# A change to a kernel

A Trainium2 kernel in raw Bass. Each change is traced through the code before it is run; then its result is given, and at the end why.

## The inputs

From the reference program:

~~~python
kernel_name = 'mk_xattn_seq_d4_seqx_r4_80d237'
~~~

The reference program's inputs, by name, type and shape:

~~~text
x: float32 [4, 512, 512]
ctx_2048: float32 [4, 512, 512]
mask_Bx1xSxS2_ff0: float32 [4, 1, 512, 512]
mask_1x1xSxS2_fc1: float32 [1, 1, 512, 512]
mask_Bx1xSxS2_ff1: float32 [4, 1, 512, 512]
L0_xattn_Wq: float32 [512, 512]
L0_xattn_bq: float32 [512]
L0_xattn_Wk: float32 [512, 128]
L0_xattn_bk: float32 [128]
L0_xattn_Wv: float32 [512, 128]
L0_xattn_bv: float32 [128]
L0_xattn_Wo: float32 [512, 512]
L0_xattn_bo: float32 [512]
L0_xattn_gamma: float32 [512]
L0_xattn_beta: float32 [512]
L1_xattn_ln1_s: float32 [512]
L1_xattn_ln1_b: float32 [512]
L1_xattn_w_qkv: float32 [512, 1536]
L1_xattn_b_qkv: float32 [1536]
L1_xattn_w_ao: float32 [512, 512]
L1_xattn_b_ao: float32 [512]
L1_xattn_ln2_s: float32 [512]
L1_xattn_ln2_b: float32 [512]
L1_xattn_w_q: float32 [512, 512]
L1_xattn_b_q: float32 [512]
L1_xattn_w_kv: float32 [512, 1024]
L1_xattn_b_kv: float32 [1024]
L1_xattn_w_co: float32 [512, 512]
L1_xattn_b_co: float32 [512]
L1_xattn_ln3_s: float32 [512]
L1_xattn_ln3_b: float32 [512]
L1_xattn_w1: float32 [512, 2048]
L1_xattn_b1: float32 [2048]
L1_xattn_w2: float32 [2048, 512]
L1_xattn_b2: float32 [512]
L2_xattn_ln1_w: float32 [512]
L2_xattn_ln1_b: float32 [512]
L2_xattn_ln2_w: float32 [512]
L2_xattn_ln2_b: float32 [512]
L2_xattn_maa_x: float32 [512]
L2_xattn_maa_w1: float32 [512, 160]
L2_xattn_maa_w2: float32 [5, 32, 512]
L2_xattn_maa_stack: float32 [1, 5, 512]
L2_xattn_time_decay: float32 [512]
L2_xattn_td_w1: float32 [512, 64]
L2_xattn_td_w2: float32 [64, 512]
L2_xattn_u: float32 [32, 16, 1]
L2_xattn_Wr: float32 [512, 512]
L2_xattn_Wk: float32 [512, 512]
L2_xattn_Wv: float32 [512, 512]
L2_xattn_Wg: float32 [512, 512]
L2_xattn_Wo: float32 [512, 512]
L2_xattn_gn_w: float32 [512]
L2_xattn_gn_b: float32 [512]
L2_xattn_ffn_maa_k: float32 [512]
L2_xattn_ffn_maa_r: float32 [512]
L2_xattn_Wfk: float32 [512, 512]
L2_xattn_Wfr: float32 [512, 512]
L2_xattn_Wfv: float32 [512, 512]
L3_xattn_ln1_w: float32 [512]
L3_xattn_ln1_b: float32 [512]
L3_xattn_ln2_w: float32 [512]
L3_xattn_ln2_b: float32 [512]
L3_xattn_maa_x: float32 [512]
L3_xattn_maa_w1: float32 [512, 160]
L3_xattn_maa_w2: float32 [5, 32, 512]
L3_xattn_maa_stack: float32 [5, 512]
L3_xattn_time_decay: float32 [512]
L3_xattn_decay_w1: float32 [512, 64]
L3_xattn_decay_w2: float32 [64, 512]
L3_xattn_faaaa: float32 [32, 16]
L3_xattn_Wr: float32 [512, 512]
L3_xattn_Wk: float32 [512, 512]
L3_xattn_Wv: float32 [512, 512]
L3_xattn_Wg: float32 [512, 512]
L3_xattn_Wo: float32 [512, 512]
L3_xattn_gn_w: float32 [512]
L3_xattn_gn_b: float32 [512]
L3_xattn_ffn_maa_k: float32 [512]
L3_xattn_ffn_maa_r: float32 [512]
L3_xattn_ffn_Wk: float32 [512, 512]
L3_xattn_ffn_Wr: float32 [512, 512]
L3_xattn_ffn_Wv: float32 [512, 512]
~~~

## The kernel

This version passes the check below. Parts that the changes do not touch are left out, as marked.

~~~python
from contextlib import ExitStack
import concourse.bass as bass
from concourse import mybir
F32 = mybir.dt.float32
F32R = mybir.dt.float32r
ALU = mybir.AluOpType
ACT = mybir.ActivationFunctionType
AX = mybir.AxisListType
P = 128
B, L, H = 4, 512, 512
C = H // P
FFN = 4
WSLOTS = 3
RING = 3
RING0 = 4
OBANK = 7
LAG = 2
PSLOTS = LAG + 1
VECTORS = ['bq0', 'bk0', 'ln1_s', 'ln1_b', 'bq1', 'bk1', 'ln2_s', 'ln2_b', 'bq2', 'bk2', 'ln3_s', 'ln3_b',
           'b1_0', 'b1_1', 'b1_2', 'b1_3']
RWKV_VECTORS = ['ln1_w', 'ln1_b', 'ln2_w', 'ln2_b', 'maa_x', 'maa_k', 'maa_w', 'maa_v', 'maa_r', 'maa_g',
                'decay', 'u', 'gn_w', 'gn_b', 'ffn_k', 'ffn_r']
for _layer in (2, 3):
    VECTORS += [f'{n}_{_layer}' for n in RWKV_VECTORS]
COL = {n: C * k for k, n in enumerate(VECTORS)}
ROWS = {0: ['bv', 'bo', 'gamma', 'beta'], 1: ['bv', 'b_ao', 'bv2', 'b_co', 'b2']}
NROWS = 4
BLOCKS = ['kv0', 'q0', 'o0', 'q1', 'k1', 'v1', 'o1', 'k2', 'v2', 'q2', 'o2',
          'up_0', 'up_1', 'down_0', 'up_2', 'down_1', 'up_3', 'down_2', 'down_3']
for _layer in (2, 3):
    BLOCKS += [f'{n}_{_layer}' for n in ('small', 'k', 'r', 'v', 'g', 'o', 'fk', 'fr', 'fv')]
SMALL_MAA, SMALL_TD1, SMALL_TD2 = 0, C * 160, C * 224
HEADS = 8
HS = 16
BLOCK = 8
NB = L // BLOCK
class Signal:
    def __init__(self, sem, known):
        self.sem, self.count, self.known, self.marks = sem, 0, known, {}
    def reach(self, *label):
        self.count += 1
        assert label not in self.marks, label
        self.marks[label] = self.count
        return self.sem, 1
    def when(self, *label):
        return self.sem, (self.known[label] if self.known is not None else 1)
class Ring:
    def __init__(self, known):
        self.labels, self.known = [], known
    def take(self, *label):
        self.labels.append(label)
        n = len(self.labels) - 1
        return RING0 + n % RING, self.labels[n - RING] if n >= RING else None
    def bank(self, *label):
        return RING0 + (self.known[label] if self.known is not None else 0) % RING
SIGNALS = ['tile_ready', 'scores_ready', 'context_ready', 'mlp_ready', 'fresh_ready',
           'act_emptied', 'dve_emptied', 'exp_done', 'act_done', 'scores_taken', 'dve_done', 'inverse_done',
           'pool_done', 'normalised']
LOADS = ['x_in', 'xT_in', 'ctx_in', 'rows_in', 'mask0_in', 'mask1_in', 'mask2_in', 's0_in', 'mixers_in', 'stack0', 'stack1', 'x_stored']
def build(nc, a, known, samples=B):
    base = -(-nc.sbuf_base // 32) * 32
    top = nc.sbuf_usable_end
    def place(name, shape, offset, dt=F32):
        n = 1
        for s in shape[1:]:
            n *= s
        assert base + offset + 4 * n <= top, (name, offset + 4 * n)
        return nc.alloc_sbuf_tensor_at(name, shape, dt, offset=base + offset), offset + -(-4 * n // 32) * 32
    at = 0
    x, at = place('x', [P, C, H], at)
    ctxT, at = place('ctxT', [P, C, L], at)
    wring, at = place('wring', [P, WSLOTS, C * H], at)
    maskA, at = place('maskA', [P, C, L], at)
    maskB, at = place('maskB', [P, C, L], at)
    neg, at = place('neg', [P, C, L], at)
    khi0, _ = place('khi0', [P, L], at - 4 * C * L, F32R)
# ... lines 77 to 82 stand in the diff
    masks, at = place('masks', [P, 16], at)
    stats, at = place('stats', [P, C, 6], at)
    moments, at = place('moments', [P, C, 2], at)
    rstd, at = place('rstd', [P, C], at)
    varep, at = place('varep', [P, C], at)
    minus_half, at = place('minus_half', [P, 32], at)
    top_common = at
    rows, at = place('rows', [P, NROWS, H], at)
    srcT, at = place('srcT', [P, C, L], at)
    v1, at = place('v1', [P, C, H], at)
    v0, _ = place('v0', [P, C, 8, 32], at - 8192)
    oT, at = place('oT', [P, C, L], at)
    probs, at = place('probs', [P, PSLOTS, C, L], at)
    xn, _ = place('xn', [P, C, H], at - 4 * PSLOTS * C * L)
    pT, at = place('pT', [P, 4, C, L], at)
    hidden, _ = place('hidden', [P, C, L], at - 4 * (4 + PSLOTS - 1) * C * L)
    hidden_hi, _ = place('hidden_hi', [P, 2, C, L], at - 4 * 4 * C * L, F32R)
    hidden_lo, _ = place('hidden_lo', [P, 2, C, L], at - 4 * 2 * C * L, F32R)
    mlp_w, _ = place('mlp_w', [P, 2, 2, C * H], at, F32R)
    qstack, at = place('qstack', [96, 2, 4, L], at, F32R)
    kstack, at = place('kstack', [96, 2, 4, L], at, F32R)
    split, at = place('split', [P, 2, L], at)
    hi, at = place('hi', [P, 4, L], at, F32R)
    lo, at = place('lo', [P, 4, L], at, F32R)
    row_max, at = place('row_max', [P, PSLOTS, C], at)
    row_sum, at = place('row_sum', [P, PSLOTS, C], at)
    row_inv, at = place('row_inv', [P, PSLOTS, C], at)
    at = top_common
    xa, at = place('xa', [P, C, L + 1], at)
    sx, at = place('sx', [P, C, L], at)
    mix, at = place('mix', [P, 4, C, L], at)
    xn2, _ = place('xn2', [P, C, H], at - 16 * C * L)
    low_z = at
    ffn_w, at = place('ffn_w', [P, 2, 2, C * H], at, F32R)
    low_act = at
    act_hi, at = place('act_hi', [P, 3, C, L], at, F32R)
    act_lo, _ = place('act_lo', [P, 4, C, L], low_z - 16 * C * L, F32R)
    zstack, over = place('zstack', [96, 5, L], low_z, F32R)
    tdh, over = place('tdh', [64, L], over)
    decay, over = place('decay', [P, C, L], low_z + 8 * C * H)
    kT, over = place('kT', [P, 2, L], over)
    rT, over = place('rT', [P, 2, L], over)
    assert over <= low_act
    z, over = place('z', [32, 2, L], low_act)
    pairs, over = place('pairs', [P, NB, 2, HS], low_act)
    other, over = place('other', [P, 4, 256], over)
    fresh, over = place('fresh', [P, NB, HS], over)
    assert over <= low_act + 8 * C * L
    mixers3, _ = place('mixers3', [96, 5 * H], at)
    w2, at = place('w2', [P, C, L // 2], at)
    w4, at = place('w4', [P, C, L // 4], at)
    w8, at = place('w8', [P, C, L // 8], at)
    vT, at = place('vT', [P, 2, L], at)
    mix_w3, over = place('mix_w3', [96, 5 * H], at, F32R)
    v_blocks, at = place('v_blocks', [P, C, 4, 2, 4, HS], at)
    k_tok, at = place('k_tok', [P, C, P], at)
    assert over <= at
    hvar, at = place('hvar', [P, C, HEADS], at)
    hroot, at = place('hroot', [P, C, HEADS], at)
    hinv, at = place('hinv', [P, C, HEADS], at)
    rk1, at = place('rk1', [P, L // 2], at)
    s0, at = place('s0', [P, C, HS], at)
    s0c, at = place('s0c', [P, C, HS], at)
    smean, at = place('smean', [P, C], at)
    mixers2, _ = place('mixers2', [96, 5 * H], low_z - 12 * C * L)
    mix_w2, over = place('mix_w2', [96, 5 * H], at, F32R)
    yT, at = place('yT', [P, L], at)
    sqT, at = place('sqT', [P, L], at)
    rstd_j, at = place('rstd_j', [P, C, HEADS, HS], at)
    gT, at = place('gT', [P, C, L], at)
# ... lines 153 to 158 left out
    yn, _ = place('yn', [P, C, L], top_common)
# ... lines 160 to 163 left out
    recT, _ = place('recT', [P, C, L], low_z - 16 * C * L)
    with ExitStack() as stack:
        ps = stack.enter_context(nc.psum_tensor('ps', [P, 8, 512], F32))
# ... lines 167 to 169 left out
        by_parity = [{n: stack.enter_context(nc.semaphore(f'{n}_{p}')) for n in SIGNALS + LOADS if n not in KEPT} for p in range(2)]
# ... lines 171 to 176 left out
        act_done, dve_done, pool_done = S['act_done'], S['dve_done'], S['pool_done']
        def col(name, c):
            return cols[:, COL[name] + c:COL[name] + c + 1]
        with nc.Block() as block:
            @block.sync
            def _(sp):
                sp.dma_start(cols[:, :], a['cols']).then_inc(setup_in, 16)
                sp.dma_start(ident[:, :], a['ident']).then_inc(setup_in, 16)
# ... lines 185 to 188 left out
        with nc.Block() as block:
            @block.gpsimd
            def _(pool):
# ... lines 192 to 196 left out
            def _(dve):
# ... lines 198 to 233 left out
        for l in (2, 3):
            SPLIT |= {f'{n}_{l}': (ffn_w, k) for k, n in enumerate(('o', 'fk', 'fr', 'fv'))}
# ... lines 236 to 246 left out
        def act_w(act, name, *first):
            buf, k = SPLIT[name]
            w_wait(act, name)
            if k >= 2:
                order = MLP_ORDER if buf is mlp_w else [f'{n}_{name[-1]}' for n in ('o', 'fk', 'fr', 'fv')]
# ... lines 252 to 266 left out
        def three(w, src):
            return ((w[0], src[0]), (w[1], src[0]), (w[0], src[1]))
        def to_T3(pe, tile, name, src, oc, fin, ready=None):
            for fc in range(C):
                if ready is not None:
                    ready(fc)
                for k, (w, x_) in enumerate(three(w_parts(name), src)):
                    m = nc.tensor.matmul(tile, w[:, fc * H + oc * P:fc * H + (oc + 1) * P], x_[:, fc, :],
                                         start=(fc == 0 and k == 0), stop=(fc == C - 1 and k == 2))
            m.then_inc(*fin)
        def to_N3(pe, tile, name, src, tc, fin=None, ready=None, begins=True, ends=True):
            for fc in range(C):
                if ready is not None:
                    ready(fc)
                for k, (w, x_) in enumerate(three(w_parts(name), src)):
                    m = nc.tensor.matmul(tile, x_[:, fc, tc * P:(tc + 1) * P], w[:, fc * H:(fc + 1) * H],
                                         start=(begins and fc == 0 and k == 0), stop=(ends and fc == C - 1 and k == 2))
            if fin is not None:
                m.then_inc(*fin)
            return m
        def to_T(pe, tile, w, src, oc, base_=0, fin=None, fcs=range(C), ready=None):
            for fc in fcs:
                if ready is not None:
                    ready(fc)
                m = nc.tensor.matmul(tile, w[:, base_ + fc * H + oc * P:base_ + fc * H + (oc + 1) * P],
                                     src[:, fc, :], start=(fc == 0), stop=(fc == C - 1))
            if C - 1 in fcs:
                m.then_inc(*fin)
        def to_N(pe, tile, w, src, tc, n=H, base_=0, fin=None, ready=None):
            for fc in range(C):
                if ready is not None:
                    ready(fc)
                m = nc.tensor.matmul(tile[:, 0:n], src[:, fc, tc * P:(tc + 1) * P],
                                     w[:, fc * H + base_:fc * H + base_ + n], start=(fc == 0), stop=(fc == C - 1))
            m.then_inc(*fin)
        def dve_stats(dve, tag, tc):
            nc.vector.bn_stats(stats[:, tc, :], x[:, tc, :]).then_inc(*dve_done.reach('stats', tag, tc))
            dve.wait_ge(*dve_done.when('stats', tag, tc))
            nc.vector.bn_aggr(moments[:, tc, :], stats[:, tc, :]).then_inc(*dve_done.reach('moments', tag, tc))
        def dve_normalise(dve, tag, tc, out):
            dve.wait_ge(*pool_done.when('rstd', tag, tc))
            nc.vector.tensor_scalar(out[:, tc, :], x[:, tc, :], moments[:, tc, 0:1], rstd[:, tc:tc + 1],
                                    ALU.subtract, ALU.mult).then_inc(*dve_done.reach('xn', tag, tc))
        def dve_norm(dve, tag, out, before, after=None):
            for tc in range(C + 1):
                if tc < C:
                    before(tc)
                    dve_stats(dve, tag, tc)
                if tc > 0:
                    dve_normalise(dve, tag, tc - 1, out)
                    if after is not None:
                        after(tc - 1)
        def pool_norm(pool, tag, eps, tiles=range(C)):
            for tc in tiles:
                pool.wait_ge(*dve_done.when('moments', tag, tc))
                nc.gpsimd.tensor_scalar(varep[:, tc:tc + 1], moments[:, tc, 1:2], 1.0, eps, ALU.mult, ALU.add)\
                    .then_inc(*pool_done.reach('varep', tag, tc))
# ... lines 324 to 340 stand in the diff
            for c in chunks:
                act.wait_ge(*tile_ready.when('lnT', tag, c))
                nc.scalar.activation(out[:, c, shift:shift + L], ps[:, ring.bank('lnT', tag, c), :], ACT.Identity,
                                     bias=col(bcol, c), scale=col(wcol, c)).then_inc(*act_emptied.reach('lnT', tag, c))
                if parts:
                    act.wait_ge(*act_emptied.when('lnT', tag, c))
                    nc.scalar.activation(hi[:, c, :], out[:, c, :], ACT.Copy).then_inc(*act_done.reach('srcT_hi', c))
        class Attention:
            def __init__(self, tag, hd, groups, vcols, vblk, voff, qblk, kblk, koff, src, oblk, bq, bk, scale, mask, rowbv, rowbo):
                self.tag, self.hd, self.groups, self.vcols = tag, hd, groups, vcols
                self.vblk, self.voff, self.qblk, self.kblk, self.koff = vblk, voff, qblk, kblk, koff
                self.src, self.oblk, self.bq, self.bk, self.scale, self.mask = src, oblk, bq, bk, scale, mask
                self.kt = 3 * hd
                self.rowbv, self.rowbo = rowbv, rowbo
                self.shared = groups == 8
                self.heads = 4 * groups
                self.owner = 'adad' if self.shared else 'aaaa'
            def qi(self, g):
                return g if self.shared else g % 2
            def ki(self, g):
                return 2 + g % 2
            def parts(self, kind, g):
                if kind == 'k' and self.shared:
                    return khi0[:, :], klo0[:, :]
                idx = self.qi(g) if kind == 'q' else self.ki(g)
                return hi[:, idx, :], lo[:, idx, :]
        cross_src = ctxT
        A0 = Attention(0, 16, 8, 128, 'kv0', 128, 'q0', 'kv0', 0, cross_src, 'o0', 0, 'bk0', 0.25, maskA, 0, 1)
        A1 = Attention(1, 32, 4, 512, 'v1', 0, 'q1', 'k1', 0, srcT, 'o1', 1, 'bk1', 32.0 ** -0.5, maskB, 0, 1)
        A2 = Attention(2, 32, 4, 512, 'v2', 0, 'q2', 'k2', 0, cross_src, 'o2', 2, 'bk2', 32.0 ** -0.5, maskA, 2, 3)
        def pe_q(pe, A, g, fcs=range(C), tile=None, ready=None):
            tile = take(pe, 'q', A.tag, g) if tile is None else tile
            to_T(pe, tile, weights(A.qblk), srcT, g, fcs=fcs, ready=ready, fin=tile_ready.reach('q', A.tag, g) if C - 1 in fcs else None)
            return tile
        def pe_k(pe, A, g, fcs=range(C), tile=None, ready=None):
            label = ('k', A.tag) if A.shared else ('k', A.tag, g)
            tile = take(pe, *label) if tile is None else tile
            to_T(pe, tile, weights(A.kblk), A.src, 0 if A.shared else g, base_=A.koff, fcs=fcs, ready=ready,
                 fin=tile_ready.reach(*label) if C - 1 in fcs else None)
            return tile
        def pe_values(pe, A, tiles=range(C)):
            w_wait(pe, A.vblk)
            for tc in tiles:
                to_N(pe, take(pe, 'v', A.tag, tc), weights(A.vblk), A.src, tc, n=A.vcols, base_=A.voff,
                     fin=tile_ready.reach('v', A.tag, tc))
        def pe_queries(pe, A, chunks=None):
            w_wait(pe, A.qblk)
            if A.tag == 0:
                pe.wait_ge(sems['xT_in'], 16)
            for g in (range(4 if A.shared else 2) if chunks is None else chunks):
                pe_q(pe, A, g, ready=(lambda fc: pe.wait_ge(*act_emptied.when('lnT', f'ln{A.tag}', fc))) if A.tag > 0 and g == 0 else None)
        def pe_attention(pe, A):
            t = A.tag
            if t == 0:
                w_wait(pe, A.kblk)
                pe.wait_ge(sems['ctx_in'], 16)
                pe_k(pe, A, 0)
                pe_queries(pe, A, (0,))
                pe_values(pe, A)
                pe_queries(pe, A, (1, 2, 3))
            if t == 1:
                pe_queries(pe, A, (0,))
                w_wait(pe, A.kblk)
                pe_k(pe, A, 0)
                pe_queries(pe, A, (1,))
                pe_k(pe, A, 1)
                pe_values(pe, A)
            if t == 2:
                pe_queries(pe, A)
                pe_values(pe, A, (2, 3))
            part = None
            for n in range(A.heads + LAG + 1):
                g, i = divmod(n, 4)
                m = n - LAG
# ... lines 415 to 420 stand in the diff
                    pair = (2 * half, 2 * half + 1)
                    if n < A.heads and not (A.shared and half == 1):
                        for qc in (range(C) if A.shared else pair):
                            if n >= 1:
                                if A.shared:
                                    pe.wait_ge(*S['scores_taken'].when(t, n - 1, qc))
                                else:
                                    pe.wait_ge(*dve_done.when('sm', t, n - 1, qc))
                            nc.tensor.matmul(ps[:, qc, :], qstack[0:A.kt, g % 2, i, qc * P:(qc + 1) * P],
                                             kstack[0:A.kt, g % 2, 0 if A.shared else i, :], start=True, stop=True)\
                                .then_inc(*S['scores_ready'].reach(t, n, qc))
                    for kc in pair:
                        if m >= 0 and mi == 0 and vg >= 0:
                            if kc == 0:
                                if first and vg > 0:
                                    pe.wait_ge(*act_done.when('context', t, (vg // 2 if A.shared else vg) - 1))
                                if vg == 0:
                                    for tc in range(C):
                                        pe.wait_ge(*dve_emptied.when('v', t, tc))
                            for h in range(4):
                                evac_wait(pe, ('pT', t, 4 * vg + h, kc))
                            for h in range(4):
                                lhs = v0[:, kc, vg, :] if A.shared else v1[:, kc, (4 * vg + h) * 32:(4 * vg + h + 1) * 32]
                                ins = nc.tensor.matmul(ps[32 * h:32 * h + 32, OBANK, :], lhs, pT[:, h, kc, :],
                                                       start=(kc == 0 and first), stop=(kc == C - 1 and final))
                            ins.then_inc(*S['context_ready'].reach(t, vg, kc))
                    if 0 <= m < A.heads:
                        for kc in pair:
                            tile = take(pe, 'pT', t, m, kc)
                            for qc in range(C):
                                if kc == 0:
                                    pe.wait_ge(*S['normalised'].when(t, m, qc))
                                ins = nc.tensor.transpose(tile[:, qc * P:(qc + 1) * P],
                                                          probs[:, m % PSLOTS, qc, kc * P:(kc + 1) * P], ident[:, :])
                            ins.then_inc(*tile_ready.reach('pT', t, m, kc))
                    if not A.shared and g + 2 < A.groups and i < 2:
                        part = (pe_q, pe_k)[i](pe, A, g + 2, fcs=(2 * half, 2 * half + 1), tile=None if half == 0 else part)
            w_wait(pe, A.oblk)
            for tc in range(C):
                to_N(pe, take(pe, 'out', t, tc), weights(A.oblk), oT, tc, fin=tile_ready.reach('out', t, tc),
                     ready=(lambda fc: pe.wait_ge(*act_done.when('context', t, fc))) if tc == 0 else None)
        stack_counts = {}
        def stack_total(A, g):
            return stack_counts[(A.tag, g)]
        totals = [0, 0]
        for A in (A0, A1, A2):
            for g in range(A.groups):
                totals[g % 2] += 16 * (15 if A.shared else 24)
                stack_counts[(A.tag, g)] = totals[g % 2]
        def sp_stack(sp, A, g, kinds='qk'):
            t, s = A.tag, sems[f'stack{g % 2}']
            def copy(out, in_):
                return sp.dma_start(out.bitcast(F32), in_.bitcast(F32))
            if g >= 2:
                sp.wait_ge(*S['scores_ready'].when(t, 4 * (g - 2) + 3, C - 1))
            elif t > 0:
                sp.wait_ge(*S['scores_ready'].when(t - 1, (31 if t == 1 else 15), C - 1))
# ... lines 478 to 517 left out
        def act_attention(act, A):
# ... lines 519 to 541 left out
            for n in range(A.heads + LAG + 1):
                g, i = divmod(n, 4)
                m = n - LAG
                if m >= 5 and (m - 1) % 4 == 0 and (not A.shared or (m // 4) % 2 == 0):
# ... lines 546 to 548 left out
                    nc.scalar.activation(oT[:, c, :], ps[:, OBANK, :], ACT.Copy).then_inc(*act_done.reach('context', t, c))
                for step in (('x0', 'e0', 'x1', 'e2', 'x2', 'x3') if A.shared else ('e0', 'e1', 'x0', 'x1', 'e2', 'e3', 'x2', 'x3', 's')):
# ... lines 551 to 558 left out
            nc.scalar.activation(oT[:, c, :], ps[:, OBANK, :], ACT.Copy).then_inc(*act_done.reach('context', t, c))
# ... lines 560 to 654 left out
                g, i = divmod(n - 1, 4)
                if not A.shared and g + 2 < A.groups:
                    if i == 1:
                        pool_split(pool, A, 'q', g + 2)
                    if i == 2:
                        pool_split(pool, A, 'k', g + 2)
                for qc in range(C):
                    pool.wait_ge(*S['inverse_done'].when(t, n - 1, qc // 2))
                    p = probs[:, (n - 1) % PSLOTS, qc, :]
                    nc.gpsimd.tensor_scalar(p, p, row_inv[:, (n - 1) % PSLOTS, qc:qc + 1], 1.0, ALU.mult, ALU.mult)\
                        .then_inc(*S['normalised'].reach(t, n - 1, qc))
        def pool_neg(pool, A):
            pool.wait_ge(sems[f'mask{A.tag}_in'], 16)
            if A.tag == 2:
                pool.wait_ge(*dve_done.when('sm', 1, 15, C - 1))
            ins = None
            for qc in range(C):
                ins = nc.gpsimd.tensor_scalar(neg[:, qc, :], A.mask[:, qc, :], -1.0, 10000.0, ALU.add, ALU.mult)
            ins.then_inc(*pool_done.reach('neg', A.tag))
        MIX_ROW = {'k': 0, 'w': 1, 'v': 2, 'r': 3, 'g': 4}
        MIX_AT = {'w': 3, 'k': 0, 'v': 1, 'r': 2, 'g': 3}
        HI_AT = {'xk2': 0, 'xr2': 1, 'gated': 2, 'kk': 2}
        def mix_wait(eng, l, name, c):
            eng.wait_ge(*(dve_done if c == C - 1 and name != 'g' else pool_done).when('mix', l, name, c))
        def pe_rwkv(pe, l):
            pe_norm_turn(pe, f'a{l}', xn2)
            w_wait(pe, f'small_{l}')
            small = weights(f'small_{l}')
            FIRST = {'k': 3, 'r': OBANK, 'v': 2}
            def mixer(part, fc):
                n0, rows_ = ((0, 128), (128, 32))[part]
                pe.wait_ge(*dve_done.when('xin', l, fc))
                m = nc.tensor.matmul(ps[0:rows_, part, :], small[:, SMALL_MAA + fc * 160 + n0:SMALL_MAA + fc * 160 + n0 + rows_],
                                     mix[:, 1, fc, :], start=(fc == 0), stop=(fc == C - 1))
                if fc == C - 1:
                    m.then_inc(*tile_ready.reach('z', l, part))
            def decay_in(fc, mixed):
                src = mix[:, MIX_AT['w'], fc, :] if mixed else xa[:, fc, 1:L + 1]
                if mixed:
                    pe.wait_ge(*dve_emptied.when('mix', l, 'w', fc))
                m = nc.tensor.matmul(ps[0:64, 2, :], small[:, SMALL_TD1 + fc * 64:SMALL_TD1 + (fc + 1) * 64], src,
                                     start=(fc == 0 and not mixed), stop=(fc == C - 1 and mixed))
                if fc == C - 1 and mixed:
                    m.then_inc(*tile_ready.reach('td', l))
            def mixing(name, c):
                f = MIX_ROW[name]
                if c == 0:
                    pe.wait_ge(*dve_done.when('z_lo', l, name))
                    pe.wait_ge(*(act_emptied.when('z', l, int(f == 4)) if name in 'vg' else act_done.when('z_hi2', l, name)))
                tile = take(pe, 'mix', l, name, c)
                nc.tensor.matmul(tile, MIX_W[l][0:96, f * H + c * P:f * H + (c + 1) * P], zstack[0:96, f, :],
                                 start=True, stop=True).then_inc(*tile_ready.reach('mix', l, name, c))
            def project(hg, name, fcs=range(C)):
                if hg == 0 and 0 in fcs:
                    w_wait(pe, f'{name}_{l}')
                tile = take(pe, f'{name}p', l, hg) if hg > 0 else ps[:, FIRST[name], :]
                to_T(pe, tile, weights(f'{name}_{l}'), mix[:, MIX_AT[name]], hg, fcs=fcs,
# ... lines 712 to 717 stand in the diff
            pe.wait_ge(*(pool_done if l == 2 else dve_done).when('mix_w', l))
            for c in range(3):
                mixing('w', c)
            decay_in(2, False)
            mixing('w', 3)
            decay_in(3, False)
            for c in range(C):
                mixing('k', c)
                decay_in(c, True)
            for c in range(C):
                mixing('r', c)
                mixer(1, c)
            for c in range(C):
                mixing('v', c)
                project(0, 'k', (c,))
            pe.wait_ge(*act_emptied.when('td', l))
            for c in range(C):
                nc.tensor.matmul(take(pe, 'decay', l, c), small[0:64, SMALL_TD2 + c * P:SMALL_TD2 + (c + 1) * P], tdh[:, :],
                                 start=True, stop=True).then_inc(*tile_ready.reach('decay', l, c))
            for c in range(C):
                mixing('g', c)
                project(0, 'r', (c,))
            project(0, 'v')
            y_bank = ps[:, OBANK, :]
            def gate(c):
                if c == 0:
                    w_wait(pe, f'g_{l}')
                to_T(pe, take(pe, 'gp', l, c), weights(f'g_{l}'), mix[:, MIX_AT['g']], c, fin=tile_ready.reach('gp', l, c),
                     ready=(lambda fc: mix_wait(pe, l, 'g', fc)) if c == 0 else None)
            def values_to_tokens(hg):
                pe.wait_ge(*act_emptied.when('vp', l, hg))
                tile = take(pe, 'vt', l, hg)
                for tc in range(C):
                    m = nc.tensor.matmul(tile[:, tc * P:(tc + 1) * P], vT[:, hg % 2, tc * P:(tc + 1) * P], centre[:, :],
                                         start=True, stop=True)
                m.then_inc(*tile_ready.reach('vt', l, hg))
            def pair_sums(hg, level):
                if level == 0 and hg > 0:
                    pe.wait_ge(*dve_done.when('y_tok', l, hg - 1, 3))
                pe.wait_ge(*dve_done.when('rk', l, hg, level))
                bank, src = ((0, rk0[:, :]), (1, rk1[:, :]), (2, rk2[:, :, :, :]))[level]
                nc.tensor.matmul(ps[:, bank, 0:256 if level == 1 else 512], head_sum[:, :], src, start=True, stop=True)\
                    .then_inc(*tile_ready.reach('sums', l, hg, level))
            def pair_sums4(hg):
                pe.wait_ge(*dve_done.when('rk', l, hg, 4))
                for part in range(2):
                    nc.tensor.matmul(take(pe, 'sums4', l, hg, part), head_sum[:, :], rk4[:, 2 * part:2 * part + 2, :, :],
                                     start=True, stop=True).then_inc(*tile_ready.reach('sums4', l, hg, part))
            def bonus_low(hg):
                if hg > 0:
                    pe.wait_ge(*act_done.when('yT', l, hg - 1))
                pe.wait_ge(*dve_emptied.when('sums', l, hg, 2))
                nc.tensor.matmul(y_bank, centre[:, :], rk0[:, :], start=True, stop=False, skip_group_check=True)
                nc.tensor.matmul(y_bank.rearrange('p (b two) -> p b two', two=2)[:, :, 1], centre[:, :], rk1[:, :],
                                 start=False, stop=False, skip_group_check=True)
                by4 = y_bank.rearrange('p (b two t) -> p b two t', two=2, t=2)
                for s in range(2):
                    m = nc.tensor.matmul(by4[:, :, 1, :], centre[:, :], rk2[:, s, :, :], start=False, stop=False,
# ... lines 776 to 785 left out
            def keys_to_tokens(hg):
                pe.wait_ge(*dve_done.when('k8', l, hg))
                tile = take(pe, 'kt', l, hg)
                for tc in range(C):
                    m = nc.tensor.transpose(tile[:, tc * P:(tc + 1) * P], kT[:, hg % 2, tc * P:(tc + 1) * P], ident[:, :])
# ... lines 791 to 821 left out
            def tokens_to_y(hg):
                pe.wait_ge(*dve_done.when('y_tok', l, hg, 3))
                for tc in range(C):
                    for p in range(4):
                        m = nc.tensor.matmul(y_bank[32 * p:32 * p + 32, tc * P:(tc + 1) * P], y_tok[:, p, tc, :], ident[:, :],
# ... lines 827 to 830 left out
                tile = take(pe, 'var', l, hg)
                for tc in range(C):
                    m = nc.tensor.matmul(tile[:, tc * HEADS:(tc + 1) * HEADS], sqT[:, tc * P:(tc + 1) * P],
                                         masks[:, 4:4 + HEADS], start=True, stop=True)
                m.then_inc(*tile_ready.reach('var', l, hg))
            def roots_to_features(hg):
                pe.wait_ge(*(dve_done if hg == C - 1 else pool_done).when('rstd_j', l, hg))
                tile = take(pe, 'rs', l, hg)
                for tc in range(C):
                    m = nc.tensor.transpose(tile[:, tc * P:(tc + 1) * P],
                                            rstd_j[:, tc, :, :].rearrange('p h j -> p (h j)'), ident[:, :])
                m.then_inc(*tile_ready.reach('rs', l, hg))
            def wo(fc, tiles=range(C)):
                if fc == 0 and 0 in tiles:
                    parts_wait(pe, f'o_{l}')
                    pe.wait_ge(*dve_done.when('y_tok', l, C - 1, 3))
                pe.wait_ge(*dve_done.when('gated_lo', l, fc))
                for tc in tiles:
                    for k, (w, x_) in enumerate(three(w_parts(f'o_{l}'), (act_hi[:, 2], act_lo[:, 2]))):
                        m = nc.tensor.matmul(ps[:, tc, :], x_[:, fc, tc * P:(tc + 1) * P], w[:, fc * H:(fc + 1) * H],
                                             start=(fc == 0 and k == 0), stop=(fc == C - 1 and k == 2), skip_group_check=True)
                    if fc == C - 1:
                        m.then_inc(*tile_ready.reach('wo', l, tc))
            def middle(hg, n):
                if hg + 1 < C:
                    project(hg + 1, 'krv'[n])
                else:
                    gate(n)
            for hg in range(C):
                values_to_tokens(hg)
                pair_sums(hg, 0)
                pair_sums(hg, 1)
                middle(hg, 0)
                pair_sums(hg, 2)
                keys_to_tokens(hg)
                if hg > 0:
                    variance(hg - 1)
                fresh_state(hg)
                pair_sums4(hg)
                bonus_low(hg)
                middle(hg, 1)
                if hg == C - 1:
                    gate(C - 1)
                if hg > 0:
                    roots_to_features(hg - 1)
                bonus_high(hg)
                from_state(hg)
                middle(hg, 2)
                if hg < C - 1:
                    tokens_to_y(hg)
            wo(0, (0, 1))
            tokens_to_y(C - 1)
            wo(0, (2, 3))
            variance(C - 1)
            wo(1)
            roots_to_features(C - 1)
            wo(2)
# ... lines 888 to 893 stand in the diff
                    for k, (w, x_) in enumerate(three(w_parts(f'fk_{l}'), (act_hi[:, 0], act_lo[:, 1]))):
                        m = nc.tensor.matmul(ps[:, c, :], w[:, fc * H + c * P:fc * H + (c + 1) * P], x_[:, fc, :],
                                             start=(fc == 0 and k == 0), stop=(fc == C - 1 and k == 2), skip_group_check=True)
                    if fc == C - 1:
                        m.then_inc(*tile_ready.reach('fk', l, c))
            parts_wait(pe, f'fr_{l}')
            for tc in range(C):
                to_N3(pe, ps[:, RING0 + tc, :], f'fr_{l}', (act_hi[:, 1], act_lo[:, 2]), tc, tile_ready.reach('fr', l, tc),
                      ready=(lambda fc: pe.wait_ge(*dve_done.when('xr2_lo', l, fc))) if tc == 0 else None)
            parts_wait(pe, f'fv_{l}')
            for tc in range(C):
# ... lines 905 to 910 stand in the diff
                    dve.wait_ge(*act_emptied.when('lnT', tag, c))
                    if c % 2 and tag[0] == 'a':
                        dve.wait_ge(*pool_done.when('sx', tag, c))
                        return
                    if c == 0:
                        dve.wait_ge(*pool_done.when('prev', tag))
                    nc.vector.tensor_tensor(sx[:, c, :], xa[:, c, 0:L], xa[:, c, 1:L + 1], ALU.subtract)\
                        .then_inc(*dve_done.reach('sx', tag, c))
                for k, (at_, name, out_label) in enumerate(mixes):
                    for c in range(C + 1):
                        if c < C:
                            if k == 0:
                                shift(c)
                                if c % 2 == 0 or tag[0] == 'f':
                                    dve.wait_ge(*dve_done.when('sx', tag, c))
                            nc.vector.scalar_tensor_tensor(mix[:, at_, c, :], sx[:, c, :], col(f'{name}_{l}', c),
                                                           xa[:, c, 1:L + 1], ALU.mult, ALU.add)\
                                .then_inc(*dve_done.reach(out_label, l, c))
                        if c > 0 and then is not None:
                            then(out_label, c - 1, at_)
            shift_mix(f'a{l}', ((1, 'maa_x', 'xin'),))
            if l == 2:
                dve.wait_ge(sems['s0_in'], 16)
                nc.vector.tensor_reduce(smean[:, :], s0[:, :, :], AX.X, ALU.add).then_inc(*dve_done.reach('s0_sum'))
                dve.wait_ge(*dve_done.when('s0_sum'))
                nc.vector.tensor_scalar(smean[:, :], smean[:, :], 1.0 / HS, None, ALU.mult).then_inc(*dve_done.reach('s0_mean'))
                dve.wait_ge(*dve_done.when('s0_mean'))
                nc.vector.tensor_tensor(s0c[:, :, :], s0[:, :, :], smean[:, :].unsqueeze(2).to_broadcast([P, C, HS]),
                                        ALU.subtract).then_inc(*dve_done.reach('s0c'))
            def mixed(name, chunks=range(C)):
                for c in chunks:
                    dve.wait_ge(*tile_ready.when('mix', l, name, c))
                    if name == 'v':
                        dve.wait_ge(*tile_ready.when('z', l, 1))
                    if name == 'g':
                        dve.wait_ge(*tile_ready.when('td', l))
                    nc.vector.scalar_tensor_tensor(mix[:, MIX_AT[name], c, :], ps[:, ring.bank('mix', l, name, c), :],
                                                   col(f'maa_{name}_{l}', c), sx[:, c, :], ALU.add, ALU.mult)\
                        .then_inc(*dve_emptied.reach('mix', l, name, c))
                    if c == C - 1 and name not in 'gw':
                        dve.wait_ge(*dve_emptied.when('mix', l, name, c))
                        m = mix[:, MIX_AT[name], c, :]
                        nc.vector.tensor_tensor(m, m, xa[:, c, 1:L + 1], ALU.add).then_inc(*dve_done.reach('mix', l, name, c))
            def z_low(name):
                dve.wait_ge(*act_done.when('z_hi', l, name))
                nc.vector.tensor_tensor(zstack[32:64, MIX_ROW[name], :], z[:, 'wkrvg'.index(name) % 2, :],
                                        zstack[0:32, MIX_ROW[name], :].bitcast(F32), ALU.subtract)\
                    .then_inc(*dve_done.reach('z_lo', l, name))
            z_low('w')
            z_low('k')
            mixed('w')
            z_low('r')
            mixed('k')
            z_low('v')
            mixed('r')
            mixed('v')
            z_low('g')
            def tokens(ap, t):
# ... lines 969 to 1147 left out
        def act_rwkv(act, l):
# ... lines 1149 to 1160 left out
            FIRST = {'k': 3, 'r': OBANK, 'v': 2}
# ... lines 1162 to 1204 left out
            def y_out(hg):
# ... lines 1206 to 1208 left out
                nc.scalar.activation(sqT[:, :], ps[:, OBANK, :], ACT.Square).then_inc(*act_done.reach('sqT', l, hg))
                nc.scalar.activation(yT[:, :], ps[:, OBANK, :], ACT.Copy).then_inc(*act_done.reach('yT', l, hg))
# ... lines 1211 to 1270 left out
            for tc in range(C):
                act.wait_ge(*tile_ready.when('fr', l, tc))
                nc.scalar.activation(gT[:, tc, :], ps[:, RING0 + tc, :], ACT.Sigmoid)\
# ... lines 1274 to 1338 left out
        with nc.Block() as block:
            @block.sync
            def _(sp):
# ... lines 1342 to 1344 left out
        for b in range(samples):
# ... lines 1346 to 1351 left out
            with nc.Block() as block:
                @block.tensor
                def _(pe):
                    pe_attention(pe, A0)
                    pe_norm_turn(pe, 'ln1', xn)
# ... lines 1357 to 1361 left out
                    pe_norm_turn(pe, 'ln2', xn)
                    pe_attention(pe, A2)
                    pe_norm_turn(pe, 'ln3', xn)
# ... lines 1365 to 1386 left out
                def _(act):
                    act_attention(act, A0)
                    act_norm(act, 'ln1', srcT, 'ln1_s', 'ln1_b')
# ... lines 1390 to 1394 left out
                    act_norm(act, 'ln2', srcT, 'ln2_s', 'ln2_b')
                    act_attention(act, A2)
                    act_w(act, 'up_0', S['scores_ready'].when(2, 15, C - 1))
                    act_norm(act, 'ln3', srcT, 'ln3_s', 'ln3_b', parts=True)
# ... lines 1399 to 1420 left out
                def _(dve):
                    dve_attention(dve, A0)
                    def affine(tc):
                        dve.wait_ge(*dve_done.when('xn', 'ln0', tc))
                        nc.vector.tensor_tensor(xn[:, tc, :], xn[:, tc, :], rows[:, 2, :], ALU.mult)\
                            .then_inc(*dve_done.reach('gamma', tc))
                    dve_norm(dve, 'ln0', xn, lambda tc: residual(dve, 0, tc), affine)
                    dve_norm(dve, 'ln1', xn, lambda tc: dve.wait_ge(*pool_done.when('x0', tc)))
                    dve_attention(dve, A1)
                    dve_norm(dve, 'ln2', xn, lambda tc: residual(dve, 1, tc))
                    dve_values(dve, A2, range(C))
                    dve_attention(dve, A2)
                    dve_norm(dve, 'ln3', xn, lambda tc: residual(dve, 2, tc))
# ... lines 1434 to 1453 left out
                def _(pool):
# ... lines 1455 to 1462 left out
                    pool_norm(pool, 'ln0', 1e-6, (0, 1))
                    for tc in range(C):
                        pool.wait_ge(*dve_done.when('gamma', tc))
                        nc.gpsimd.tensor_tensor(x[:, tc, :], xn[:, tc, :], rows[:, 3, :], ALU.add)\
                            .then_inc(*pool_done.reach('x0', tc))
                        if tc + 2 < C:
                            pool_norm(pool, 'ln0', 1e-6, (tc + 2,))
                    pool_norm(pool, 'ln1', 1e-5)
                    pool_neg(pool, A1)
                    pool.wait_ge(sems['rows_in'], 32)
                    pool_bias(pool, 1, A1.rowbo, lambda e, tc: e.wait_ge(*dve_done.when('xn', 'ln1', tc)))
                    pool_attention(pool, A1)
                    pool_norm(pool, 'ln2', 1e-5)
# ... lines 1476 to 1478 left out
                    pool_bias(pool, 2, A2.rowbo, lambda e, tc: e.wait_ge(*dve_done.when('xn', 'ln2', tc)))
                    pool_attention(pool, A2)
                    pool_w(pool, 'up_0')
                    pool_norm(pool, 'ln3', 1e-5)
                    pool.wait_ge(sems['rows_in'], 48)
                    pool_w(pool, 'up_1')
                    pool_bias(pool, 'mlp', 0, lambda e, tc: e.wait_ge(*dve_done.when('xn', 'ln3', tc)))
# ... lines 1486 to 1495 left out
                def _(sp):
# ... lines 1497 to 1506 left out
                    sp.wait_ge(*pool_done.when('x0', C - 1))
# ... lines 1508 to 1527 left out
                    sp.wait_ge(*tile_ready.when('lnT', 'ln3', C - 1))
# ... lines 1529 to 1546 left out
        with nc.Block() as block:
            @block.sync
            def _(sp):
# ... lines 1550 to 1560 left out
def _arrays(v):
# ... lines 1562 to 1587 left out
    for l in (2, 3):
# ... lines 1589 to 1596 left out
        for n, w in (('k', g('Wk')), ('r', g('Wr')), ('v', g('Wv')), ('g', g('Wg')), ('o', g('Wo')),
                     ('fk', wf['k']), ('fr', wf['r']), ('fv', wf['v'])):
            blk[f'{n}_{l}'] = _block(w.T)
        ms = g('maa_stack').reshape(5, H)
        vec |= {f'{n}_{l}': g(n) for n in ('ln1_w', 'ln1_b', 'ln2_w', 'ln2_b', 'maa_x', 'gn_w', 'gn_b')}
        vec |= {f'maa_{n}_{l}': ms[i] for i, n in enumerate('kwvrg')}
# ... lines 1603 to 1608 left out
    d['ident'] = np.eye(P, dtype=np.float32)
# ... lines 1610 to 1620 left out
def kernel(**inputs):
# ... lines 1622 to 1626 left out
    for _ in range(2):
# ... lines 1628 to 1633 left out
~~~

## The check

Each version is built for the chip and then run in the instruction-level simulator with its race detector on. The run must end, and the outputs must be finite and agree with the reference within bounds. A version can fail by a data race, a semaphore race, a deadlock, NaN or inf, wrong values, a read of memory that it has not written, or a refusal by the build. The simulator fills memory that was never written with NaN and refuses most reads of bytes that still belong to an earlier tile.

## Change 1, to the kernel above

~~~diff
--- before.py
+++ after.py
@@ -77,6 +77,7 @@
     klo0, _ = place('klo0', [P, L], at - 4 * (C - 1) * L, F32R)
     cols, at = place('cols', [P, C * len(VECTORS)], at)
     scaled, at = place('scaled', [P, 3 * C], at)
+    steady, _ = place('steady', [P, 2 * P], at)
     ident, at = place('ident', [P, P], at)
     head_sum, at = place('head_sum', [P, P], at)
     centre, at = place('centre', [P, P], at)
@@ -324,17 +325,35 @@
                 pool.wait_ge(*pool_done.when('varep', tag, tc))
                 nc.gpsimd.tensor_tensor(rstd[:, tc:tc + 1], varep[:, tc:tc + 1], minus_half[:, 0:1], ALU.pow)\
                     .then_inc(*pool_done.reach('rstd', tag, tc))
+        def fill(pe, tile, n):
+            for _ in range(n):
+                nc.tensor.matmul(tile[:, 0:2 * P], ident[:, :], steady[:, :], start=True, stop=True)
         def pe_turn(pe, tag, src, what, wait, matrix=None):
             for c in range(C):
                 tile = take(pe, what, tag, c)
                 for t in range(C):
-                    wait(pe, c, t)
+                    wait(pe, c, t, tile)
                     m = nc.tensor.transpose(tile[:, t * P:(t + 1) * P], src[:, t, c * P:(c + 1) * P],
                                             (ident if matrix is None else matrix)[:, :])
                 m.then_inc(*tile_ready.reach(what, tag, c))
+        FILL = {'ln1': (2, 2, 3, 4), 'ln2': (0, 0, 0, 0), 'ln3': (0, 0, 7, 3)}
+        for l in (2, 3):
+            FILL |= {f'a{l}': (0, 0, 7, 3), f'f{l}': (6, 6, 6, 3)}
         def pe_norm_turn(pe, tag, src):
-            def wait(pe, c, t):
+            def wait(pe, c, t, tile):
                 if c == 0:
+                    if (tag, t) == ('ln1', 0):
+                        fill(pe, tile, 3)
+                        pe.wait_ge(*dve_done.when('moments', 'ln0', 3))
+                        fill(pe, tile, 5)
+                        pe.wait_ge(*pool_done.when('rstd', 'ln0', 3))
+                        fill(pe, tile, 4)
+                        pe.wait_ge(*pool_done.when('x0', 2))
+                        fill(pe, tile, 5)
+                        pe.wait_ge(*dve_done.when('moments', tag, 0))
+                        fill(pe, tile, 5)
+                        pe.wait_ge(*pool_done.when('rstd', tag, 0))
+                    fill(pe, tile, FILL[tag][t])
                     pe.wait_ge(*dve_done.when('xn', tag, t))
             pe_turn(pe, tag, src, 'lnT', wait)
         def act_norm(act, tag, out, wcol, bcol, shift=0, parts=False, chunks=range(C)):
@@ -415,6 +434,10 @@
                 mg, mi = divmod(m, 4)
                 vg = mg - 1
                 first, final = (vg % 2 == 0, vg % 2 == 1) if A.shared else (True, True)
+                if t == 0 and n in (1, 2):
+                    fill(pe, ps[:, OBANK, :], 6 - 2 * n)
+                if t == 2 and n == 0:
+                    fill(pe, ps[:, OBANK, :], 5)
                 if n < A.heads and i == 0:
                     pe.wait_ge(sems[f'stack{g % 2}'], stack_total(A, g))
                 for half in range(2):
@@ -712,6 +735,7 @@
                      fin=tile_ready.reach(f'{name}p', l, hg) if C - 1 in fcs else None,
                      ready=(lambda fc: mix_wait(pe, l, name, fc)) if hg == 0 else None)
             for fc in range(C):
+                fill(pe, ps[:, 1, :], (3, 2, 3, 0)[fc])
                 mixer(0, fc)
             decay_in(0, False)
             decay_in(1, False)
@@ -888,6 +912,7 @@
             wo(3)
             pe_norm_turn(pe, f'f{l}', xn2)
             parts_wait(pe, f'fk_{l}')
+            fill(pe, ps[:, 0, :], 7)
             for fc in range(C):
                 pe.wait_ge(*dve_done.when('xk2_lo', l, fc))
                 for c in range(C):
@@ -905,6 +930,8 @@
                 to_N3(pe, ps[:, tc, :], f'fv_{l}', (act_hi[:, 2], act_lo[:, 3]), tc, tile_ready.reach('fv', l, tc),
                       ready=(lambda fc: pe.wait_ge(*dve_done.when('kk_lo', l, fc))) if tc == 0 else None)
             pe.wait_ge(*act_emptied.when('fr', l, C - 1))
+            if l == 3:
+                fill(pe, ps[:, RING0, :], 5)
         def dve_rwkv(dve, l):
             def shift_mix(tag, mixes, then=None):
                 def shift(c):
~~~

### Trace

1. Hunks in order.
   - `place('steady', [P, 2 * P], at)` discards the returned offset. `steady` is 1024 bytes per partition at the offset where `ident` (512 bytes) and then `head_sum` (512 bytes) start.
   - `fill(pe, tile, n)` is new: n matmuls `ident` x `steady` into `tile[:, 0:2 * P]`, fp32, start and stop set.
   - `pe_turn` passes `tile` to `wait`. `FILL` is a new table. `pe_norm_turn` issues fills into the taken ring bank (4 to 6), plus extra waits on `dve_done` and `pool_done` for `ln1`.
   - `pe_attention` fills bank 7 (`OBANK`) at t=0, n=1 and 2, and at t=2, n=0.
   - `pe_rwkv` fills bank 1 before `mixer(0, fc)` for fc = 0, 1 and 2, bank 0 before `fk`, and bank 4 at the end for l=3.

2. Is `steady` ever written under its own name? No line does so, but its bytes are those of `ident` and `head_sum`. `ident` is loaded by `sp.dma_start(ident[:, :], a['ident'])` in the setup block. `head_sum` is read whole as an operand in `pair_sums`; its writer is in the lines left out. The layout keeps its old offsets, since `at` is not advanced, so there is no growth. The same style of aliasing is used by `khi0` over `neg`. Both operands of the fill are F32 in SBUF with 128 partitions, and the output is 256 fp32 columns, 1 KiB of a 2 KiB bank. The operands are legal. The aliased bytes carry finite constants, provided that the unseen writer of `head_sum` precedes the sample blocks.

3. What does one fill write? The Trainium skill's TensorE page gives a matmul as lhsT.T @ rhs. Since `ident` comes from `np.eye`, the result is `steady` itself: columns 0..127 become the identity and columns 128..255 become `head_sum`. With start set it overwrites and does not add.

4. Do the `ln1` waits hang? PE waits for `moments ln0 3`, `rstd ln0 3`, `x0 2`, `moments ln1 0`, `rstd ln1 0`, then `xn ln1 t`. The labels exist: `pool_norm(pool, 'ln0', 1e-6, (0, 1))` and `(tc + 2,)` for tc=0 and 1 cover tiles 0..3. `x0` is reached by Pool after `gamma`, and `moments ln1 0` by DVE after `x0 0`. `rstd ln1 0` comes after Pool finishes all `x0`. The `ln0` residual uses the `out` matmuls of A0, which PE has issued earlier. None of these producers needs the `ln1` transposes. No cycle appears.

5. Ring bank in `pe_norm_turn`, `ln1`, c=0. `tile = take(pe, what, tag, c)` precedes every fill; its body is left out, but the same bank is then written by the transposes, so whatever frees it for them frees it for the fill too. Trip t=0: the `ln1` prelude fills, then `fill(pe, tile, FILL[tag][t])` with 2, then the wait on `xn 0`, then the transpose into `tile[:, 0:128]`. The fills land before the transpose, which overwrites their columns 0..127.

6. Trip t=1, same c=0 and same tile. `FILL['ln1'][1]` is 2, so two matmuls write `tile[:, 0:256]` after the t=0 transpose wrote `tile[:, 0:128]`. Is that transpose lost? The TensorE page says that matmuls start and complete in program order, and a transpose is a matmul in transpose mode. Therefore columns 0..127 now hold the identity. The t=1 transpose then rewrites only 128..255.

7. Trip t=2: `FILL['ln1'][2]` is 3, so columns 0..255 become identity and `head_sum`; the t=1 transpose is lost as well. Trip t=3: 4 more fills leave the same bytes. Columns 256..511 receive the t=2 and t=3 transposes and stay right. Then `m.then_inc(*tile_ready.reach(what, tag, c))` publishes the bank.

8. Does a later line restore columns 0..255 before they are read? For c=1 a new tile is taken and `if c == 0` is false. ACT waits `tile_ready.when('lnT', tag, c)` and reads `ps[:, ring.bank('lnT', tag, c), :]` in full, with scale and bias, into `out[:, c, ...]`. So `srcT[:, 0, 0:256]` holds scaled identity and `head_sum` entries in place of features 0..127 of tokens 0..255. Nothing restores them.

9. Other tags. `ln2` is all zeros and harmless. `ln3`, `a2` and `a3` have (0, 0, 7, 3): the fill at t=2 destroys transposes 0 and 1 for c=0. `f2` and `f3` have (6, 6, 6, 3): the same loss, from t=1 on. So A1, the MLP and both RWKV layers all take wrong activations, and the output carries them through the residuals.

10. Could a detector object first? The overwrites are PE after PE in one bank, ordered by the queue as step 6 states, with one row position (partitions 0..127). ACT reads only after the final increment of the last transpose. No cross-engine access is unordered here.

11. Bank 7. At t=0, n=1 and 2, the first context matmul needs m >= 4, so n=6, and it begins with start; the fill precedes it on PE. At t=2, n=0, A1's output projection already waited `act_done.when('context', t, fc)` for all four chunks, so ACT has read bank 7. At t=0 of later samples the previous use is in an earlier block.

12. Bank 1 in `pe_rwkv`: part 1 of the mixer starts there later with start set, and part 0 uses bank 0. The earlier contents of bank 1 feed `x`, whose `xn` PE waited for in `pe_norm_turn`; the exact reader is left out. Bank 0 before `fk`: the `wo` results feed `xn` of `f{l}`, waited likewise, and fk starts afresh. Bank 4 at the end: `act_emptied.when('fr', l, C - 1)` precedes the fill, and ACT reads tc=0 before tc=3.

13. `pe_turn` now calls `wait` with four arguments; the only printed caller was updated. Any other caller would be in left-out lines.

14. Ranking. The certain fault, on every schedule, is steps 6 to 8: fills between the transposes of one tile wipe columns 0..255 already produced. The values are finite, ordered and initialised, so the run should end normally with outputs far from the reference. The unseen reader of bank 1 and any unseen `pe_turn` caller are only possible faults. The forecast is wrong values.

Verdict before the run: it gives wrong values (chance of passing: 3 in 100).

### Result

The version read memory that it had not written, or went out of bounds.

~~~text
RuntimeError: Attempt to read data for sbuf tensor steady_59 (id: 16) accessed memory that's potentially conflicting with
  - ident_60 (line 68, 
~~~

## Trying a fix

The message names a read through `steady_59` (id 16) of bytes that conflict with `ident_60`; line 68 belongs to `ident_60`, and the text is cut there. `place('steady', [P, 2 * P], at)` drops its offset, so 1024 bytes start at 66368, where `ident` and then `head_sum` lie. Nothing writes `steady`, yet `fill` reads it; step 2 wrongly allowed that. Advancing `at` would move `gT`'s end from 212608 to 213632, past the limit of about 208 KiB. A repair needs an initialised operand without new room: `ident`, with two 128-column matmuls for each 256-column one. Steps 6 to 9 found a second fault: fills between transposes overwrite finished columns. Each must stay in the columns that the next transpose rewrites.

~~~diff
--- before.py
+++ after.py
@@ -78,5 +78,4 @@
     cols, at = place('cols', [P, C * len(VECTORS)], at)
     scaled, at = place('scaled', [P, 3 * C], at)
-    steady, _ = place('steady', [P, 2 * P], at)
     ident, at = place('ident', [P, P], at)
     head_sum, at = place('head_sum', [P, P], at)
@@ -327,6 +326,6 @@
                     .then_inc(*pool_done.reach('rstd', tag, tc))
         def fill(pe, tile, n):
-            for _ in range(n):
-                nc.tensor.matmul(tile[:, 0:2 * P], ident[:, :], steady[:, :], start=True, stop=True)
+            for _ in range(2 * n):
+                nc.tensor.matmul(tile[:, 0:P], ident[:, :], ident[:, :], start=True, stop=True)
         def pe_turn(pe, tag, src, what, wait, matrix=None):
             for c in range(C):
@@ -354,5 +353,5 @@
                         fill(pe, tile, 5)
                         pe.wait_ge(*pool_done.when('rstd', tag, 0))
-                    fill(pe, tile, FILL[tag][t])
+                    fill(pe, tile[:, t * P:(t + 1) * P], FILL[tag][t])
                     pe.wait_ge(*dve_done.when('xn', tag, t))
             pe_turn(pe, tag, src, 'lnT', wait)
~~~

Fills now read only `ident`, which the transposes already read under that name, and the layout returns to the passing one. Each fill before transpose t covers exactly the 128 columns that this transpose overwrites, so no finished transpose is lost. Fills in banks 0, 1, 4 and 7 precede later starts or follow the last read. The remaining risk is a left-out reader of one of those banks, or an added wait in `ln1`; both look ordered, so a pass is likely. Chance of passing: 88 in 100.

The patched version passed the check.

The run confirms that `ident` as both operands, with the narrowed fills, passes the check; the patched version was not run on a chip. The patch cures the refused read and gives up `steady` and one 256-column matmul per fill for two of 128. No run tested the `tile[:, t * P:(t + 1) * P]` hunk alone, so its need rests on the code.

## Why change 1 failed

The check states the rule that decides the case: most reads of bytes that still belong to an earlier tile are refused. Before the change, the transposes read the identity through `ident`, the name under which `sp.dma_start(ident[:, :], a['ident'])` writes it.

To the read of `steady` in `fill` only the checker objects. The tensors are plain addresses, and at least the first 512 bytes are the loaded identity. A chip would still suffer from the separate overwrite of finished transposes (not run).

The trace in hindsight. Step 2 went wrong. It asked whether `steady` is ever written under its own name, answered "No line does so", and then set that aside with "its bytes are those of `ident` and `head_sum`". It assumed that finite bytes at the address satisfy the check. The comparison with `khi0` over `neg` covers only sharing of space, not reading one name's data through another.

Setting `steady[:, :]` in `fill` beside the load of `ident` would have shown the refusal. Step 14's "initialised" falls with it, and so do its ranking and its forecast of a normal end: the t=0 attention fill comes before any `pe_norm_turn`. Step 10 asked whether a detector could object first, but it weighed only the order of accesses and not the ownership of the bytes that the fill reads.

Steps 6 to 9 describe a second fault that follows from the code, but no run showed it by itself. In the patched version the `ln1` prelude fills still use column block 0, but they come before transpose 0.

To carry over. When a change places a new tensor over existing ones, find, for all the bytes that it reads through the new name, a write through that name before the read, with no write through another name in between. In this simulator valid bytes written under another name do not count for most reads.
